# Edge-record buffer layout in DRAM and the clearing of each bucket's last pair of record tiles

A Trainium2 kernel in raw Bass, reviewed for correctness before it was run.

## The reference

~~~python
import numpy as np
import jax
import jax.numpy as jnp
def _softmax(x, axis=-1):
    return jax.nn.softmax(x, axis=axis)
def _gelu(x):
    return jax.nn.gelu(x, approximate=True)
def _silu(x):
    return jax.nn.silu(x)
def _sigmoid(x):
    return jax.nn.sigmoid(x)
def _layernorm(x, axis=-1, eps=1e-05):
    m = jnp.mean(x, axis=axis, keepdims=True)
    v = jnp.var(x, axis=axis, keepdims=True)
    return (x - m) / jnp.sqrt(v + eps)
def _scatter_add(tgt, idx, src, axis=0):
    return tgt.at[idx].add(src)
def _segment_sum(src, seg, n):
    return jax.ops.segment_sum(src, seg, n)
kernel_name = 'mk_gnn_preln_d1_gnn_r32_1899c2'
def setup_inputs(seed: int=0):
    np.random.seed(seed)
    _w = jnp.asarray
    def _rec_inputs():
        import jax
        import jax.numpy as jnp
        _gk = jax.random.key(seed)
        x = -0.0006008 + 1.001 * jax.random.normal(jax.random.fold_in(_gk, 1), (3125, 256), jnp.float32)
        _s = jax.random.randint(jax.random.fold_in(_gk, 2), (25000,), 0, 3125, jnp.int32)
        _d = jax.random.randint(jax.random.fold_in(_gk, 3), (25000,), 0, 3125, jnp.int32)
        _loop = jnp.arange(3125, dtype=jnp.int32)
        src = jnp.concatenate([_s, _d, _loop])
        dst = jnp.concatenate([_d, _s, _loop])
        _o = jnp.argsort(dst, stable=True)
        src = src[_o]
        dst = dst[_o]
        edge_attr_16 = 0.000130101 + 1.00012 * jax.random.normal(jax.random.fold_in(_gk, 11), (53125, 16), jnp.float32)
        return (x, src, dst, edge_attr_16)
    x, src, dst, edge_attr_16 = _rec_inputs()
    def _L0_gnn_setup():
        import jax, jax.numpy as jnp
        import numpy as np
        N, NODE_DIM, EDGE_DIM, HIDDEN, E = (10000, 256, 16, 512, 10000)
        key = jax.random.key(seed)
        ks = jax.random.split(key, 12)
        def lin(kw, kb, fan_in, fan_out):
            bound = 1.0 / np.sqrt(fan_in)
            W = jax.random.uniform(kw, (fan_in, fan_out), jnp.float32, -bound, bound)
            b = jax.random.uniform(kb, (fan_out,), jnp.float32, -bound, bound)
            return (W, b)
        node_features = jax.random.normal(ks[0], (N, NODE_DIM), jnp.float32)
        edge_index = jax.random.randint(ks[1], (2, E), 0, N, jnp.int32)
        edge_features = jax.random.normal(ks[2], (E, EDGE_DIM), jnp.float32)
        mW1, mb1 = lin(ks[3], ks[4], 2 * NODE_DIM + EDGE_DIM, HIDDEN)
        mW2, mb2 = lin(ks[5], ks[6], HIDDEN, NODE_DIM)
        uW1, ub1 = lin(ks[7], ks[8], 2 * NODE_DIM, HIDDEN)
        uW2, ub2 = lin(ks[9], ks[10], HIDDEN, NODE_DIM)
        return {'node_features': node_features, 'edge_index': edge_index, 'edge_features': edge_features, 'mW1': mW1, 'mb1': mb1, 'mW2': mW2, 'mb2': mb2, 'uW1': uW1, 'ub1': ub1, 'uW2': uW2, 'ub2': ub2}
    _L0_gnn_all = _L0_gnn_setup()
    _L0_gnn_in = {k: v for k, v in _L0_gnn_all.items() if k in ('mW1', 'mb1', 'mW2', 'mb2', 'uW1', 'ub1', 'uW2', 'ub2')}
    del _L0_gnn_all
    return {'x': x, 'src': src, 'dst': dst, 'edge_attr_16': edge_attr_16, 'L0_gnn_mW1': _L0_gnn_in['mW1'], 'L0_gnn_mb1': _L0_gnn_in['mb1'], 'L0_gnn_mW2': _L0_gnn_in['mW2'], 'L0_gnn_mb2': _L0_gnn_in['mb2'], 'L0_gnn_uW1': _L0_gnn_in['uW1'], 'L0_gnn_ub1': _L0_gnn_in['ub1'], 'L0_gnn_uW2': _L0_gnn_in['uW2'], 'L0_gnn_ub2': _L0_gnn_in['ub2']}
def reference(x, src, dst, edge_attr_16, L0_gnn_mW1, L0_gnn_mb1, L0_gnn_mW2, L0_gnn_mb2, L0_gnn_uW1, L0_gnn_ub1, L0_gnn_uW2, L0_gnn_ub2):
    import jax
    import jax.numpy as jnp
    def _L0_gnn_ref(node_features, edge_index, edge_features, mW1, mb1, mW2, mb2, uW1, ub1, uW2, ub2):
        import jax, jax.numpy as jnp
        import numpy as np
        N, NODE_DIM, EDGE_DIM, HIDDEN, E = (10000, 256, 16, 512, 10000)
        i_idx = edge_index[0]
        j_idx = edge_index[1]
        node_i = node_features[i_idx]
        node_j = node_features[j_idx]
        msg_input = jnp.concatenate([node_i, node_j, edge_features], axis=-1)
        h = jax.nn.relu(msg_input @ mW1 + mb1)
        messages = h @ mW2 + mb2
        aggregated = jax.ops.segment_sum(messages, i_idx, num_segments=node_features.shape[0])
        update_input = jnp.concatenate([node_features, aggregated], axis=-1)
        u = jax.nn.relu(update_input @ uW1 + ub1)
        updated = u @ uW2 + ub2
        return node_features + updated
    edge_index = jnp.stack([src, dst])
    h = jnp.maximum(_layernorm(x, axis=-1), 0.0)
    x = x + _L0_gnn_ref(h, edge_index, edge_attr_16, L0_gnn_mW1, L0_gnn_mb1, L0_gnn_mW2, L0_gnn_mb2, L0_gnn_uW1, L0_gnn_ub1, L0_gnn_uW2, L0_gnn_ub2)
    return x
_drawn_inputs = setup_inputs
def setup_inputs(seed=0):
    import zlib
    import numpy as np
    out = dict(_drawn_inputs(seed))
    spreads = {}
    factors = {'edge_attr_16': 3.414, 'L0_gnn_mb1': 4.067, 'L0_gnn_ub1': 8.0, 'L0_gnn_ub2': 3.476}
    for name, (base, spread) in spreads.items():
        noise = np.random.default_rng([zlib.crc32(name.encode()), seed]).standard_normal(out[name].shape)
        drawn = base * np.exp(spread * noise) if base else spread * noise
        out[name] = jnp.asarray(drawn.astype(out[name].dtype))
    for name, factor in factors.items():
        out[name] = (out[name] * factor).astype(out[name].dtype)
    return out
~~~

## The kernel before

This version passed the check below.

Parts that the change does not touch are left out, as marked.

~~~python
import concourse.bass as bass
import numpy as np
from concourse import mybir
from contextlib import ExitStack
def gnn_layer_kernel(nc, x, src, dst, edge_attr, mW1, mb1, mW2, mb2, uW1, ub1, uW2, ub2, out):
    f32, f32r, bf16, i32 = mybir.dt.float32, mybir.dt.float32r, mybir.dt.bfloat16, mybir.dt.int32
    ALU = mybir.AluOpType
    ACT = mybir.ActivationFunctionType
    AX = mybir.AxisListType
    ds = bass.ds
    N, D = x.shape
    E, DE = edge_attr.shape
    H = mW1.shape[1]
    NP = 125
    NT = N // NP
    EC = E // NP
    KD = D // 128
    KH = H // 128
    PAIR = 256
    RING = 4
    UNROLL = 16
    NPAIR = (E + NT * (PAIR - 1)) // PAIR
    NPAIR += -(NPAIR - 2 * RING) % UNROLL
    MIN_PAIRS = -(-E // PAIR)
    NTILE = 2 * NPAIR
    BC = EC // NT
    NSLOT = 8
    REC = 2 + NSLOT * DE // 2
    AHEAD = 3
    FIRST = 2
    EPS = 1e-5
    ROUND = 12582912.0
    assert NP * NT == N and NP * EC == E and BC * NT == EC and NT % 2 == 1
    records = nc.dram_tensor("records", (128 * NTILE, REC), f32).ap()
    B_dram = nc.dram_tensor("B_dram", (N, H), f32).ap()
    cnt_dram = nc.dram_tensor("cnt_dram", (NT, NP), f32).ap()
    U_dram = nc.dram_tensor("U_dram", (NT, 128, KH * NP), f32).ap()
    xh_dram = nc.dram_tensor("xh_dram", (NT, NP, D), f32).ap()
    upd_dram = nc.dram_tensor("upd_dram", (KH, 128, H), f32).ap()
    ctx = ExitStack()
    with ctx:
        def sb(name, shape, dt=f32):
            return ctx.enter_context(nc.sbuf_tensor(name, shape, dt))
        def sem(name):
            return ctx.enter_context(nc.semaphore(name))
        def carver(flat):
            used = [0]
            def carve(rows, words):
                used[0] += words
                assert used[0] <= flat.shape[1]
                return flat[0:rows, used[0] - words:used[0]]
            return carve
        w_in = sb("w_in", [128, KH, H])
        w_src, w_dst = w_in[:, 0:KD, :], w_in[:, KD:KH, :]
        w_upd = w_in
        w_node = sb("w_node", [128, KD, H])
        w_out = w_node[:, :, :].rearrange("p k (a d) -> p (k a) d", d=D)
        w_edge = sb("w_edge", [128, H], bf16)
        q_upd = sb("q_upd", [128, KH])
        mb2_cols = sb("mb2_cols", [128, KD])
        iota1 = sb("iota1", [128, 128])
        iotab = sb("iotab", [128, 128], bf16)
        part1 = sb("part1", [128, 1])
        ident = sb("ident", [128, 128])
        identb = sb("identb", [128, 128], bf16)
        ones = sb("ones", [128, 128])
        epsc = sb("epsc", [128, 1])
        pair_bucket = sb("pair_bucket", [1, NPAIR], i32)
        last_pair = sb("last_pair", [1, NT], i32)
        S = sb("S", [128, NT, H])
        S_flat = S[:, :, :].rearrange("p t w -> p (t w)")
        carve = carver(S_flat)
        x_all = carve(NP, NT * D).rearrange("p (t d) -> p t d", d=D)
        cnt_sb = carve(NP, NT)
        cntT_sb = carve(NT, NP)
        zero_from = NT * D + NT + NP
        src_i = carve(NP, EC).bitcast(i32)
        dst_i = carve(NP, EC).bitcast(i32)
        place = carve(NP, EC).bitcast(i32)
        place_f = carve(NP, EC)
        local1 = carve(NP, EC)
        bucket = carve(NP, EC)
        small = carve(NP, 6 * NT).rearrange("p (k a) -> p k a", a=NT)
        small_i = carve(NP, NT).bitcast(i32)
        pair_iota = carve(NT, NPAIR)
        ended = carve(NT, NPAIR)
        ends_diag = carve(NT, NT)
        bias1 = carve(1, 2 * H)
        bias_out = carve(1, D)
        ub2_rows = carve(NP, D)
        before = carve(NP, NP)
        we = [carve(DE, H)] + [carve(DE, H // 2).bitcast(bf16) for _ in range(3)]
        mid = sb("mid", [128, RING * 2 * H])
        g = mid[:, :].rearrange("p (r u h) -> p r u h", r=RING, u=2)
        carve = carver(mid[:, :])
        zero = carve(128, 8 * REC)
        recb_f = carve(NP, 2 * BC * REC)
        recb = recb_f.rearrange("p (r c w) -> p r c w", r=2, c=BC)
        recb_i = recb_f.bitcast(i32).rearrange("p (r c w) -> p r c w", r=2, c=BC)
        recb_bf = recb_f.bitcast(bf16).rearrange("p (r c w) -> p r c w", r=2, c=BC)
        row_i = carve(NP, 2 * BC).bitcast(i32).rearrange("p (r c) -> p r c", r=2)
        upd_sb = [carve(128, H)]
        ea = carve(NP, 2 * BC * DE).rearrange("p (r c d) -> p r c d", r=2, c=BC)
        carve = carver(mid[:, :])
        S_t = carve(NP, H)
        ST = carve(128, KH * 128).rearrange("p (c n) -> p c n", n=128)
        o_sb = carve(NP, D)
        U_t = carve(128, 2 * KH * NP).rearrange("p (b n) -> p b n", b=2)
        rec = sb("rec", [128, RING * 2 * REC])
        rec_i = rec[:, :].bitcast(i32).rearrange("p (r u w) -> p r u w", r=RING, u=2)
        rec_bf = rec[:, :].bitcast(bf16).rearrange("p (r u w) -> p r u w", r=RING, u=2)
        hot_b = rec[0:NP, 0:(BC * NT + 1) // 2].bitcast(bf16)[:, 0:BC * NT].rearrange("p (c a) -> p c a", a=NT)
        selb = sb("selb", [128, RING, 2, 128], bf16)
        upd_sb.append(selb[:, :, :, :].rearrange("p r u n -> p (r u n)").bitcast(f32))
        eT = sb("eT", [128, 2, 2, 128], bf16)
        hid = sb("hid", [128, 2, H])
        hT = hid[:, 0, 0:KD * 128].rearrange("p (k n) -> p k n", n=128)
        stat = hid[0:NP, 0, KD * 128:KD * 128 + 16]
        h_t = hid[0:NP, 1, 0:D]
        def sharing(name, *sets):
            for tensors in sets:
                with ExitStack() as one:
                    yield [one.enter_context(nc.sbuf_tensor(*t)) for t in tensors]
            sb(name, [128, max(sum(int(np.prod(shape[1:])) for _, shape, _ in tensors) for tensors in sets)])
        (run_t, hot_t), (A_hi, A_lo), (late,) = sharing(
            "kept1", (("run_t", [NP, NT * EC], f32), ("hot_t", [NP, NT * EC], f32)),
            (("A_hi", [NP, NT, H], f32r), ("A_lo", [NP, NT, H], f32r)),
            (("late", [128, 2 * NT * H], f32),))
        run_f, hot_f = run_t[:, :], hot_t[:, :]
        run = run_f.rearrange("p (a c) -> p a c", c=EC)
        hot = hot_f.rearrange("p (a c) -> p a c", c=EC)
        carve = carver(late[:, :])
        U_all = carve(128, NT * KH * NP)
        xh_all = carve(NP, NT * D)
        cnt_rows = carve(128, N)
        (tiles,), (sel, selT, hid_hi, hid_lo) = sharing(
            "kept2", (("tiles", [128, (4 + KD) * H], f32),),
            (("sel", [128, 2, 2, 128], f32r), ("selT", [128, 2, 2, 128], f32r),
             ("hid_hi", [128, 2, H], f32r), ("hid_lo", [128, 2, H], f32r)))
        B_sb = tiles[0:NP, 0:H]
        U_sb = tiles[:, H:H + KH * NP]
        hot_n = tiles[0:NP, 2 * H:2 * H + (BC * NP + 1) // 2].bitcast(bf16)[:, 0:BC * NP].rearrange(
            "p (c n) -> p c n", n=NP)
        w_agg = tiles[:, 0:KD * H].rearrange("p (k h) -> p k h", k=KD)
        w_msg2 = tiles[:, KD * H:4 * H].rearrange("p (k d) -> p k d", d=D)
        m2T = tiles[:, 4 * H:].rearrange("p (k h) -> p k h", k=KD)
        ps = ctx.enter_context(nc.psum_tensor("ps", [128, 8, 512], f32))
# ... lines 148 to 154 left out
        zeroed = [sem(f"zeroed{share}") for share in range(3)]
        tail_zeroed, last_pair_set = sem("tail_zeroed"), sem("last_pair_set")
        chain = sem("chain")
        counts_set, counts_summed, order_done = sem("counts_set"), sem("counts_summed"), sem("order_done")
# ... lines 159 to 163 left out
        hT_done, B_done, A_done, U_done = sem("hT_done"), sem("B_done"), sem("A_done"), sem("U_done")
        hT_set, B_set, A_hi_set, A_lo_set, U_set = (sem("hT_set"), sem("B_set"), sem("A_hi_set"), sem("A_lo_set"),
                                                    sem("U_set"))
        B_stored, U_stored, S_zeroed = sem("B_stored"), sem("U_stored"), sem("S_zeroed")
        xh_stored = [sem(f"xh_stored{r}") for r in range(2)]
        rec_loaded = [sem(f"rec_loaded{r}") for r in range(RING)]
        gathered = [[sem(f"gathered{r}_{u}") for u in range(2)] for r in range(RING)]
        selb_set, transposed, lhs_set = sem("selb_set"), sem("transposed"), sem("lhs_set")
        lo_set = sem("lo_set")
        z_done, z_summed, hid_set, pair_done, S_added = (sem("z_done"), sem("z_summed"), sem("hid_set"),
                                                         sem("pair_done"), sem("S_added"))
        upd_loaded = sem("upd_loaded")
        late_loaded = [sem(f"late_loaded{b}") for b in range(2)]
        m2T_done, m2T_set, upd_done, upd_set = sem("m2T_done"), sem("m2T_set"), sem("upd_done"), sem("upd_set")
        cnt_set, cntT_done, cntT_set = sem("cnt_set"), sem("cntT_done"), sem("cntT_set")
        ub2_done, q_set = sem("ub2_done"), sem("q_set")
        upd_stored = [sem(f"upd_stored{b}") for b in range(2)]
        S_t_set, ST_done, ST_set, node_step = sem("S_t_set"), sem("ST_done"), sem("ST_set"), sem("node_step")
        u_done, u_summed, u_set = sem("u_done"), sem("u_summed"), sem("u_set")
        o_done, o_set, o_stored = sem("o_done"), sem("o_set"), sem("o_stored")
        nop_engines = []
        block = ctx.enter_context(nc.Block())
        def wait(eng, s, n):
            if isinstance(n, int):
                if n > 0:
                    eng.wait_ge(s, n)
            else:
                eng.wait_ge(s, n)
                if eng in nop_engines:
                    eng.nop(nofuse=True)
        def over_blocks(eng, step):
            for t in range(3):
                step(t, t % 2, t // 2)
            with eng.Fori(1, NT // 2 - 1) as i:
                step(2 * i + 1, 1, i)
                step(2 * i + 2, 0, i + 1)
            for t in range(NT - 2, NT):
                step(t, t % 2, t // 2)
        def next_build(build, t, r, n):
            if isinstance(t, int) and t < 2:
                build(t + 2, r, 1)
            elif not (isinstance(t, int) and t in (2, NT - 1)):
                build(t + 1, 1 - r, n + r)
        def over_pairs(eng, step):
            for j in range(RING):
                step(j, j, 0)
            with eng.Fori(0, (NPAIR - 2 * RING) // UNROLL) as i:
                for s in range(UNROLL):
                    step(UNROLL * i + RING + s, s % RING, UNROLL // RING * i + 1 + s // RING)
            for j in range(NPAIR - RING, NPAIR):
                step(j, j % RING, j // RING)
        def is_last(j, n):
            return isinstance(j, int) and j >= n
        rec_v = records.rearrange("(p c) w -> p (c w)", c=NTILE)
        SHARES = (0, (NT + 2) // 3, (NT + 3) // 2, NT)
        def zero_last_pairs(eng, share):
            eng.wait_ge(last_pair_set, 1)
            eng.wait_ge(tail_zeroed, 16)
            with eng.Fori(SHARES[share], SHARES[share + 1]) as a:
                k = eng.value_load(last_pair[0:1, ds(a, 1)], min_val=0, max_val=NPAIR - 1)
                eng.dma_start(rec_v[:, ds(2 * REC * k, 2 * REC)], zero[:, 0:2 * REC]).then_inc(zeroed[share], 16)
        @block.sync
        def _(sp):
            nop_engines.append(sp)
            sp.dma_start(src_i, src.rearrange("(p c) -> p c", c=EC)).then_inc(ids_loaded, 16)
            sp.dma_start(dst_i, dst.rearrange("(p c) -> p c", c=EC)).then_inc(ids_loaded, 16)
            ea_v = edge_attr.rearrange("(p b c) d -> p b (c d)", b=NT, c=BC)
            for r in range(2):
                sp.dma_start(ea[:, r, :, :].rearrange("p c d -> p (c d)"), ea_v[:, r, :]).then_inc(ea_loaded[r], 16)
            sp.wait_ge(zero_set, 1)
            sp.dma_start(rec_v[:, 2 * REC * MIN_PAIRS:].rearrange("p (b w) -> p b w", w=2 * REC),
                         zero[:, 0:2 * REC].rearrange("p (o w) -> p o w", o=1).to_broadcast(
                             [128, NPAIR - MIN_PAIRS, 2 * REC])).then_inc(tail_zeroed, 16)
            for w, m in ((w_agg, uW1[D:2 * D, :]), (w_msg2, mW2)):
                sp.dma_start(w, m.rearrange("(k p) h -> p k h", p=128)).then_inc(w3_loaded, 16)
            for k in range(KD):
                sp.dma_start(mb2_cols[:, k:k + 1], mb2[k * 128:(k + 1) * 128].rearrange("(p o) -> p o", o=1)
                             ).then_inc(w3_loaded, 16)
            for w, m in ((w_src, mW1[0:D, :]), (w_dst, mW1[D:2 * D, :]), (w_node[:, :, :], uW1[0:D, :])):
                sp.dma_start(w, m.rearrange("(k p) h -> p k h", p=128)).then_inc(w_loaded, 16)
            for row, b in ((bias1[:, 0:H], mb1), (bias1[:, H:2 * H], ub1), (bias_out, ub2)):
                sp.dma_start(row, b.rearrange("(o h) -> o h", o=1)).then_inc(w_loaded, 16)
            sp.dma_start(we[0], mW1[2 * D:2 * D + DE, :]).then_inc(we_loaded, 16)
            sp.dma_start(x_all, x.rearrange("(t p) d -> p t d", p=NP)).then_inc(x_loaded, 16)
            zero_last_pairs(sp, 0)
            def load_edges(t, r, n):
                if not (isinstance(t, int) and t < 2):
                    wait(sp, rec_built, t - 1)
                    sp.dma_start(ea[:, r, :, :].rearrange("p c d -> p (c d)"),
                                 ea_v[:, ds(t, 1), :].rearrange("p b w -> p (b w)")).then_inc(ea_loaded[r], 16)
                if isinstance(t, int) and t == 2:
                    sp.wait_ge(we_split, 1)
                    for k in range(NSLOT):
                        sp.dma_start(w_edge[k * DE:(k + 1) * DE, :], we[1 + k % 3]).then_inc(we_placed, 16)
            over_blocks(sp, load_edges)
            sp.wait_ge(U_done, NT)
            sp.wait_ge(hot_used, NT)
            sp.wait_ge(cntT_set, 1)
            sp.dma_start(cnt_dram[:, :], cntT_sb).then_inc(cnt_stored, 16)
            for r in range(2):
                sp.wait_ge(scattered[r], 16 * BC * (NT // 2 + 1 - r))
            def load_records(j, s, n):
                wait(sp, transposed, j - RING + 1)
                wait(sp, z_summed, 2 * (j - RING + 1))
                sp.dma_start(rec[:, s * 2 * REC:(s + 1) * 2 * REC],
                             rec_v[:, ds(2 * REC * j, 2 * REC)]).then_inc(rec_loaded[s], 16)
            over_pairs(sp, load_records)
            for b in range(2):
                sp.wait_ge(upd_stored[b], 16 * (KH // 2))
            sp.dma_start(w_upd[:, :, :], upd_dram.rearrange("k p h -> p k h")).then_inc(upd_loaded, 16)
            sp.dma_start(w_out, uW2.rearrange("(k p) h -> p k h", p=128)).then_inc(upd_loaded, 16)
            sp.wait_ge(z_done, 2 * NPAIR)
            for r in range(2):
                sp.wait_ge(xh_stored[r], 16 * (NT // 2 + 1 - r))
            sp.wait_ge(U_stored, 16 * NT)
            sp.wait_ge(cnt_stored, 16)
            def load_late(t, r, n):
                wait(sp, late_loaded[r], 48 * n)
                sp.dma_start(U_all[:, ds(KH * NP * t, KH * NP)], U_dram[ds(t, 1), :, :].rearrange("t p n -> p (t n)")
                             ).then_inc(late_loaded[r], 16)
                sp.dma_start(xh_all[:, ds(D * t, D)], xh_dram[ds(t, 1), :, :].rearrange("t p d -> p (t d)")
                             ).then_inc(late_loaded[r], 16)
                sp.dma_start(cnt_rows[:, ds(NP * t, NP)], cnt_dram[ds(t, 1), :].to_broadcast([128, NP])
                             ).then_inc(late_loaded[r], 16)
            over_blocks(sp, load_late)
        @block.gpsimd
        def _(pool):
            nop_engines.append(pool)
            nc.gpsimd.memset(zero, 0.0).then_inc(zero_set, 1)
            for out_ap, pattern, base, mult in ((iota1[:, :], [[1, 128]], 1, 0), (part1[:, :], [[0, 1]], 1, 1),
                                                (pair_iota, [[1, NPAIR]], 0, 0)):
                nc.gpsimd.iota(out_ap, pattern=pattern, base=base, channel_multiplier=mult,
                               allow_small_or_imprecise_dtypes=True).then_inc(iota_set, 1)
            zero_last_pairs(pool, 2)
# ... lines 298 to 320 left out
        def _(act):
# ... lines 322 to 332 left out
            def rest(t, r):
                wait(act, A_done, t + 1)
                a.copy(A_hi[:, ds(t, 1), :], ps[0:NP, 2:3, :]).then_inc(A_hi_set, 1)
                wait(act, U_done, t + 1)
                wait(act, U_stored, 16 * t)
                a.copy(U_sb, ps[:, 3, 0:KH * NP]).then_inc(U_set, 1)
                wait(act, U_set, t + 1)
                act.dma_start(U_dram[ds(t, 1), :, :].rearrange("t p n -> p (t n)"), U_sb).then_inc(U_stored, 16)
                wait(act, xh_set, 2 * t + 2)
                act.dma_start(xh_dram[ds(t, 1), :, :].rearrange("t p d -> p (t d)"),
                              x_all[:, ds(t, 1), :].rearrange("p t d -> p (t d)")).then_inc(xh_stored[r], 16)
            def step(t, r, n):
                next_build(build, t, r, n)
# ... lines 346 to 356 left out
                wait(act, B_set, t + 1)
                act.dma_start(B_dram.rearrange("(t p) h -> p t h", p=NP)[:, ds(t, 1), :],
                              B_sb.rearrange("p (t h) -> p t h", t=1)).then_inc(B_stored, 16)
            build(0, 0, 0)
# ... lines 361 to 381 left out
            def pair(j, s, n):
                if not is_last(j, NPAIR - 1):
                    evacuate(j + 1, (s + 1) % 2)
                wait(act, selb_set, j + 1)
# ... lines 386 to 393 left out
            evacuate(0, 0)
            over_pairs(act, pair)
            def evacuate_sums(t):
                wait(act, ST_done, t + 1)
                wait(act, u_done, t)
                a.copy(ST[:, :, 0:NP], ps[:, 0, :].rearrange("p (c n) -> p c n", n=128)[:, :, 0:NP]).then_inc(ST_set, 1)
            def store(t):
                wait(act, o_set, t + 1)
                act.dma_start(out.rearrange("(t p) d -> p t d", p=NP)[:, ds(t, 1), :],
                              o_sb.rearrange("p (t d) -> p t d", t=1)).then_inc(o_stored, 16)
            def finish(t, r, n):
                if not is_last(t, NT - 1):
                    evacuate_sums(t + 1)
                wait(act, u_summed, t + 1)
                wait(act, o_done, t - 1)
                a.activation(U_t[:, r, :], U_all[:, ds(KH * NP * t, KH * NP)], ACT.Relu).then_inc(u_set, 1)
                if not (isinstance(t, int) and t == 0):
                    store(t - 1)
            evacuate_sums(0)
            over_blocks(act, finish)
            store(NT - 1)
            act.wait_ge(o_stored, 16 * NT)
        @block.vector
        def _(dve):
            v = nc.vector
            steps = [0]
            def link(ins):
                steps[0] += 1
                ins.then_inc(chain, 1)
                dve.wait_ge(chain, steps[0])
            dve.wait_ge(zero_set, 1)
            dve.wait_ge(iota_set, 3)
            dve.wait_ge(ids_loaded, 32)
            link(v.tensor_copy(local1, src_i))
            link(v.tensor_scalar(bucket, local1, 1.0 / NP, -(NP // 2) / NP, ALU.mult, ALU.add))
            link(v.tensor_scalar_add(bucket, bucket, ROUND))
            link(v.tensor_scalar_add(bucket, bucket, -ROUND))
            cols0, cum, cnt, pairs, ends, base = (small[:, k, :] for k in range(6))
            link(v.tensor_scalar_add(cols0, iota1[0:NP, 0:NT], -1.0))
            link(v.tensor_tensor(hot, bucket.rearrange("p (o c) -> p o c", o=1).to_broadcast([NP, NT, EC]),
                                 cols0.rearrange("p (a o) -> p a o", o=1).to_broadcast([NP, NT, EC]), ALU.is_equal))
            v.tensor_scalar(before, iota1[0:NP, 0:NP], part1[0:NP, :], None, ALU.is_gt)
            v.memset(epsc[:, :], EPS)
            v.memset(ones[:, :], 1.0)
            link(v.tensor_tensor_scan(run_f, hot_f, hot_f, 0.0, ALU.add, ALU.max))
            link(v.tensor_copy(cum, run[:, :, EC - 1:EC].rearrange("p a o -> p (a o)")))
            link(v.tensor_copy(cnt[:, 0:1], cum[:, 0:1]))
            v.tensor_tensor(cnt[:, 1:NT], cum[:, 1:NT], cum[:, 0:NT - 1], ALU.subtract).then_inc(counts_set, 1)
            v.tensor_copy(iotab[:, :], iota1[:, :])
            for m in (ident, identb):
                v.tensor_scalar(m[:, :], iota1[:, :], part1[:, :], None, ALU.is_equal)
            link(v.tensor_scalar_add(local1, local1, 1.0))
            v.scalar_tensor_tensor(local1, bucket, -float(NP), local1, ALU.mult, ALU.add).then_inc(const_set, 1)
            dve.wait_ge(counts_summed, 1)
            tot_ps, bef_ps = ps[0:NP, 0, 0:NT], ps[0:NP, 1, 0:NT]
            link(v.tensor_scalar_add(small_i, tot_ps, float(PAIR - 1)))
            link(v.tensor_scalar(small_i, small_i, 8, None, ALU.logical_shift_right))
            link(v.tensor_copy(pairs, small_i))
            link(v.tensor_tensor_scan(ends, pairs, pairs, 0.0, ALU.add, ALU.max))
            v.tensor_scalar(last_pair[:, :], ends[0:1, :], -1.0, 0.0, ALU.add, ALU.max).then_inc(last_pair_set, 1)
            link(v.tensor_tensor(base, ends, pairs, ALU.subtract))
            link(v.scalar_tensor_tensor(base, base, float(PAIR), bef_ps, ALU.mult, ALU.add))
            v.tensor_scalar_add(base, base, -1.0).then_inc(order_started, 1)
            dve.wait_ge(order_started, 1)
            link(v.tensor_tensor(base[:, 1:NT], base[:, 1:NT], cum[:, 0:NT - 1], ALU.subtract))
            def places(c0, c1):
                c, w = slice(c0, c1), c1 - c0
                link(v.tensor_tensor(run[:, :, c], run[:, :, c],
                                     base.rearrange("p (a o) -> p a o", o=1).to_broadcast([NP, NT, w]), ALU.add))
                link(v.tensor_tensor(run[:, :, c], run[:, :, c], hot[:, :, c], ALU.mult))
                link(v.tensor_reduce(place_f[:, c], run[:, :, c].rearrange("p a c -> p c a"), AX.X, ALU.add))
                link(v.tensor_copy(src_i[:, c], place_f[:, c]))
                link(v.tensor_scalar(place[:, c], src_i[:, c], 127, None, ALU.bitwise_and))
                link(v.tensor_scalar(src_i[:, c], src_i[:, c], 7, None, ALU.logical_shift_right))
                link(v.scalar_tensor_tensor(place[:, c], place[:, c], float(NTILE), src_i[:, c], ALU.mult, ALU.add))
            places(0, FIRST * BC)
            def ended_buckets():
                link(v.tensor_tensor(ends_diag, ends[0:NT, :], ident[0:NT, 0:NT], ALU.mult))
                link(v.tensor_reduce(ends_diag[:, 0:1], ends_diag, AX.X, ALU.add))
                v.tensor_scalar(ended, pair_iota, ends_diag[:, 0:1], None, ALU.is_ge).then_inc(ended_set, 1)
            def split_edge_weights():
                dve.wait_ge(we_loaded, 16)
                link(v.tensor_copy(we[1], we[0]))
                link(v.tensor_tensor(we[0], we[0], we[1], ALU.subtract))
                link(v.tensor_copy(we[2], we[0]))
                v.tensor_tensor(we[3], we[0], we[2], ALU.subtract).then_inc(we_split, 1)
            def build(t, r, n):
                slots = recb_bf[:, r, :, 4:].rearrange("p c (k d) -> p c k d", d=DE)
                e = ea[:, r, :, :]
                wait(dve, scattered[r], 16 * BC * n)
                cols = ds(BC * t, BC)
                v.tensor_copy(recb_i[:, r, :, 0], dst_i[:, cols])
                v.tensor_copy(recb[:, r, :, 1], local1[:, cols])
                v.tensor_copy(row_i[:, r, :], place[:, cols])
                wait(dve, e1_set, t + 1)
                v.tensor_tensor(e, e, slots[:, :, 0, :], ALU.subtract).then_inc(r1_set, 1)
                wait(dve, e2_set, t + 1)
                v.tensor_tensor(
                    slots[:, :, 6:8, :], e.rearrange("p c (o d) -> p c o d", o=1).to_broadcast([NP, BC, 2, DE]),
                    slots[:, :, 3:4, :].to_broadcast([NP, BC, 2, DE]), ALU.subtract).then_inc(rec_built, 1)
            def low_A(t):
                wait(dve, A_hi_set, t + 1)
                v.tensor_tensor(A_lo[:, ds(t, 1), :], ps[0:NP, 2:3, :], A_hi[:, ds(t, 1), :].bitcast(f32),
                                ALU.subtract).then_inc(A_lo_set, 1)
            def step(t, r, n):
                next_build(build, t, r, n)
                if isinstance(t, int) and t == 0:
                    split_edge_weights()
                else:
                    low_A(t - 1)
                cols = ds(BC * t, BC)
                if isinstance(t, int) and t == 0:
                    dve.wait_ge(upd_done, KH)
                    dve.wait_ge(x_loaded, 16)
                    dve.wait_ge(ub2_done, 1)
                    dve.wait_ge(buckets_counted, 1)
                    link(v.tensor_copy(ub2_rows, ps[0:NP, 7, 0:D]))
                    v.tensor_copy(pair_bucket[:, :], ps[0:1, 6, 0:NPAIR]).then_inc(order_done, 1)
                if not (isinstance(t, int) and t < 2):
                    wait(dve, xh_stored[r], 16 * n)
                    v.tensor_copy(x_all[:, ds(t - 2, 1), :], zero[0:NP, 0:D].rearrange("p (t d) -> p t d", t=1))
                xt = x_all[:, ds(t, 1), :].rearrange("p t d -> p (t d)")
                v.bn_stats(stat[:, 0:6], xt).then_inc(norm_step, 1)
                wait(dve, norm_step, 3 * t + 1)
# ... lines 518 to 522 left out
                wait(dve, hT_done, t)
                v.tensor_scalar(h_t, xt, stat[:, 6:7], stat[:, 9:10], ALU.subtract, ALU.mult).then_inc(h_set, 1)
                wait(dve, h_set, 2 * t + 1)
                v.tensor_scalar_max(h_t, h_t, 0.0).then_inc(h_set, 1)
                wait(dve, h_set, 2 * t + 2)
                v.tensor_tensor(xt, xt, h_t, ALU.add).then_inc(xh_set, 1)
                wait(dve, xh_set, 2 * t + 1)
                v.tensor_tensor(xt, xt, ub2_rows, ALU.add).then_inc(xh_set, 1)
                wait(dve, hot_used, t)
                v.tensor_tensor(hot_b, bucket[:, cols].rearrange("p (c o) -> p c o", o=1).to_broadcast([NP, BC, NT]),
                                cols0.rearrange("p (o a) -> p o a", o=1).to_broadcast([NP, BC, NT]), ALU.is_equal)
                v.tensor_tensor(hot_n, local1[:, cols].rearrange("p (c o) -> p c o", o=1).to_broadcast([NP, BC, NP]),
                                iota1[0:NP, 0:NP].rearrange("p (o n) -> p o n", o=1).to_broadcast([NP, BC, NP]),
                                ALU.is_equal).then_inc(hot_set, 1)
            build(0, 0, 0)
            build(1, 1, 0)
# ... lines 539 to 556 left out
            def one_hots(j, s, n):
# ... lines 558 to 560 left out
                v.tensor_tensor(selb[:, s, :, :], iotab[:, :].rearrange("p (o n) -> p o n", o=1).to_broadcast([128, 2, 128]),
                                rec_bf[:, s, :, 3:4].to_broadcast([128, 2, 128]), ALU.is_equal).then_inc(selb_set, 1)
            def bucket_of(j):
                return v.value_load(pair_bucket[0:1, ds(j, 1)], min_val=0, max_val=NT - 1)
            def add_sums(j, s, k):
                row = S[0:NP, ds(k, 1), :].rearrange("p t w -> p (t w)")
                wait(dve, pair_done, j + 1)
                wait(dve, S_added, j)
                v.tensor_tensor(row, row, S_ps[s % 2], ALU.add).then_inc(S_added, 1)
            def pair(j, s, n):
                first = isinstance(j, int) and j == 0
                k = None if first else bucket_of(j - 1)
                for u in range(2):
                    wait(dve, gathered[s][u], 16 * n + 16)
                    wait(dve, z_done, 2 * j + u + 1)
                    v.tensor_tensor(g[:, s, u, :], z_ps[:, u, :], g[:, s, u, :], ALU.add).then_inc(z_summed, 1)
                if not first:
                    add_sums(j - 1, (s - 1) % RING, k)
                if not is_last(j, NPAIR - AHEAD):
                    one_hots(j + AHEAD, (s + AHEAD) % RING, n + (s + AHEAD) // RING)
                wait(dve, hid_set, 2 * j + 2)
                v.scalar_tensor_tensor(hid_lo[:, s % 2, :], g[:, s, 1, :], 0.0, hid_hi[:, s % 2, :].bitcast(f32),
                                       ALU.max, ALU.subtract).then_inc(lo_set, 1)
            for j in range(AHEAD):
                one_hots(j, j, 0)
            over_pairs(dve, pair)
            add_sums(NPAIR - 1, RING - 1, bucket_of(NPAIR - 1))
            dve.wait_ge(S_added, NPAIR)
            dve.wait_ge(hid_set, 2 * NPAIR)
            dve.wait_ge(lo_set, NPAIR)
            def stage(t):
                wait(dve, ST_done, t)
                v.tensor_copy(S_t, S[0:NP, ds(t, 1), :].rearrange("p t w -> p (t w)")).then_inc(S_t_set, 1)
            def output(t):
                wait(dve, o_done, t + 1)
                wait(dve, o_stored, 16 * t)
                v.tensor_tensor(o_sb, ps[0:NP, 4, 0:D], xh_all[:, ds(D * t, D)], ALU.add).then_inc(o_set, 1)
            def finish(t, r, n):
                if not is_last(t, NT - 1):
                    stage(t + 1)
                wait(dve, late_loaded[r], 48 * n + 48)
                for c in range(KH):
                    U = U_all[:, ds(KH * NP * t + c * NP, NP)]
                    last = v.scalar_tensor_tensor(U, cnt_rows[:, ds(NP * t, NP)], q_upd[:, c:c + 1], U,
                                                  ALU.mult, ALU.add)
                last.then_inc(node_step, 1)
                wait(dve, node_step, t + 1)
                wait(dve, u_done, t + 1)
                U = U_all[:, ds(KH * NP * t, KH * NP)]
                v.tensor_tensor(U, ps[:, 3, 0:KH * NP], U, ALU.add).then_inc(u_summed, 1)
                if not (isinstance(t, int) and t == 0):
                    output(t - 1)
# ... lines 613 to 616 left out
        def _(pe):
# ... lines 618 to 643 left out
            pe.wait_ge(ended_set, 1)
            mm(ps[0:1, 6, 0:NPAIR], ones[0:NT - 1, 0:1], ended[0:NT - 1, :], start=True, stop=True
               ).then_inc(buckets_counted, 1)
            def step(t, r, n):
# ... lines 648 to 691 left out
            def pre_relu(j, s, u, k):
# ... lines 693 to 695 left out
                for n, part in enumerate((A_hi, A_lo)):
                    mm(z_ps[:, u, :], selT[0:NP, b, u, :], part[:, ds(k, 1), :].rearrange("p t h -> p (t h)"),
                       start=n == 0, stop=False)
                mm(z_ps[:, u, :], eT[:, b, u, :], w_edge[:, :], start=False, stop=True).then_inc(z_done, 1)
# ... lines 700 to 709 left out
            def pair(j, s, n):
                first = isinstance(j, int) and j == 0
                k = nc.tensor.value_load(pair_bucket[0:1, ds(j, 1)], min_val=0, max_val=NT - 1)
                if not (isinstance(j, int) and j < 2):
                    sums(j - 2, (s - 2) % RING, 1)
                pre_relu(j, s, 0, k)
                if not is_last(j, NPAIR - 1):
                    transposes(j + 1, (s + 1) % RING)
                if not first:
# ... lines 719 to 722 left out
            over_pairs(pe, pair)
            sums(NPAIR - 2, RING - 2, 1)
            for u in range(2):
                sums(NPAIR - 1, RING - 1, u)
            pe.wait_ge(upd_loaded, 32)
            def transpose_sums(t):
# ... lines 729 to 756 left out
_INS = ['x', 'src', 'dst', 'edge_attr_16', 'L0_gnn_mW1', 'L0_gnn_mb1', 'L0_gnn_mW2', 'L0_gnn_mb2', 'L0_gnn_uW1',
        'L0_gnn_ub1', 'L0_gnn_uW2', 'L0_gnn_ub2']
def kernel(**inputs):
# ... lines 760 to 765 left out
    for name in _INS:
        a = _np.ascontiguousarray(inputs[name])
        arrays[f"in_{name}_dram"] = a
        args.append(nc.dram_tensor(f"in_{name}_dram", a.shape, _mybir.dt.from_np(a.dtype), kind="ExternalInput").ap())
    shape = inputs['x'].shape
    args.append(nc.dram_tensor("out_dram", shape, _mybir.dt.float32, kind="ExternalOutput").ap())
# ... lines 772 to 775 left out
~~~

## The change

Each bucket's last pair of record tiles must be zeroed before the scatter, because its tail slots may stay unfilled. A bucket without edges has no pair of its own, so the change gives each bucket a private spare pair behind the NPAIR real ones and sends an empty bucket's clearing there. The buffer grows by NT pairs, and the bulk clearing of the tail stays limited to the real pairs. Three vector instructions compute the target pair as `ends - 1`, or as `NPAIR + a` when bucket `a` has no pair.

~~~diff
--- before.py
+++ after.py
@@ -21,9 +21,9 @@
     UNROLL = 16
     NPAIR = (E + NT * (PAIR - 1)) // PAIR
     NPAIR += -(NPAIR - 2 * RING) % UNROLL
     MIN_PAIRS = -(-E // PAIR)
-    NTILE = 2 * NPAIR
+    NTILE = 2 * (NPAIR + NT)
     BC = EC // NT
     NSLOT = 8
     REC = 2 + NSLOT * DE // 2
     AHEAD = 3
@@ -84,8 +84,9 @@
         small_i = carve(NP, NT).bitcast(i32)
         pair_iota = carve(NT, NPAIR)
         ended = carve(NT, NPAIR)
         ends_diag = carve(NT, NT)
+        to_spare = carve(1, NT)
         bias1 = carve(1, 2 * H)
         bias_out = carve(1, D)
         ub2_rows = carve(NP, D)
         before = carve(NP, NP)
@@ -219,9 +220,9 @@
         def zero_last_pairs(eng, share):
             eng.wait_ge(last_pair_set, 1)
             eng.wait_ge(tail_zeroed, 16)
             with eng.Fori(SHARES[share], SHARES[share + 1]) as a:
-                k = eng.value_load(last_pair[0:1, ds(a, 1)], min_val=0, max_val=NPAIR - 1)
+                k = eng.value_load(last_pair[0:1, ds(a, 1)], min_val=0, max_val=NPAIR + NT - 1)
                 eng.dma_start(rec_v[:, ds(2 * REC * k, 2 * REC)], zero[:, 0:2 * REC]).then_inc(zeroed[share], 16)
         @block.sync
         def _(sp):
             nop_engines.append(sp)
@@ -230,9 +231,9 @@
             ea_v = edge_attr.rearrange("(p b c) d -> p b (c d)", b=NT, c=BC)
             for r in range(2):
                 sp.dma_start(ea[:, r, :, :].rearrange("p c d -> p (c d)"), ea_v[:, r, :]).then_inc(ea_loaded[r], 16)
             sp.wait_ge(zero_set, 1)
-            sp.dma_start(rec_v[:, 2 * REC * MIN_PAIRS:].rearrange("p (b w) -> p b w", w=2 * REC),
+            sp.dma_start(rec_v[:, 2 * REC * MIN_PAIRS:2 * REC * NPAIR].rearrange("p (b w) -> p b w", w=2 * REC),
                          zero[:, 0:2 * REC].rearrange("p (o w) -> p o w", o=1).to_broadcast(
                              [128, NPAIR - MIN_PAIRS, 2 * REC])).then_inc(tail_zeroed, 16)
             for w, m in ((w_agg, uW1[D:2 * D, :]), (w_msg2, mW2)):
                 sp.dma_start(w, m.rearrange("(k p) h -> p k h", p=128)).then_inc(w3_loaded, 16)
@@ -449,9 +450,12 @@
             link(v.tensor_scalar_add(small_i, tot_ps, float(PAIR - 1)))
             link(v.tensor_scalar(small_i, small_i, 8, None, ALU.logical_shift_right))
             link(v.tensor_copy(pairs, small_i))
             link(v.tensor_tensor_scan(ends, pairs, pairs, 0.0, ALU.add, ALU.max))
-            v.tensor_scalar(last_pair[:, :], ends[0:1, :], -1.0, 0.0, ALU.add, ALU.max).then_inc(last_pair_set, 1)
+            link(v.scalar_tensor_tensor(to_spare, cols0[0:1, :], NPAIR + 1.0, ends[0:1, :], ALU.add, ALU.subtract))
+            link(v.scalar_tensor_tensor(to_spare, pairs[0:1, :], 0.0, to_spare, ALU.is_equal, ALU.mult))
+            v.scalar_tensor_tensor(last_pair[:, :], ends[0:1, :], -1.0, to_spare, ALU.add, ALU.add
+                                   ).then_inc(last_pair_set, 1)
             link(v.tensor_tensor(base, ends, pairs, ALU.subtract))
             link(v.scalar_tensor_tensor(base, base, float(PAIR), bef_ps, ALU.mult, ALU.add))
             v.tensor_scalar_add(base, base, -1.0).then_inc(order_started, 1)
             dve.wait_ge(order_started, 1)
~~~

## The check

The check is the build for the chip, then a run in the instruction-level simulator with its race detector on. The run must end, and the outputs must be finite and agree with the reference within bounds. The ways it can end:

A. it passes
B. a data race: two accesses to the same memory (SBUF, PSUM or DRAM) that nothing orders, a PSUM bank conflict among them
C. a semaphore race: a wait that different increments can meet, or an increment or clear that is not ordered with a wait and can change what the wait sees
D. deadlock or hang: instructions wait on each other for ever, whether the build finds the cycle, the simulator stops, or the run times out
E. NaN or inf turns up in an output or on the way
F. wrong values: finite, but they differ from the reference by more than the check allows
G. a read of memory that was never written or still holds another tile's data, or an access out of bounds
H. the build refuses the kernel: no space, an operand or instruction that the hardware rules do not allow, or a check of the builder such as low-precision accumulation
I. the chip stops the program with an error

## The review, before the run

Sizes: N=3125, E=53125, NT=25, EC=425, BC=17, REC=66. NPAIR = 59500//256 = 232, and 224 is already a multiple of UNROLL. MIN_PAIRS is 208. NTILE goes from 464 to 514.

**Index arithmetic.**
- `cols0` holds 0..24, since `iota1` starts at 1.
- The first new instruction gives `a + 233 - ends`. The operand order matches the existing `scalar_tensor_tensor(local1, bucket, -float(NP), local1, ...)`.
- The second multiplies by `pairs == 0`.
- The third gives `ends - 1` for a bucket with pairs and `a + 232` for an empty one, so values lie in 0..256.
- All are small integers and exact in fp32. The float-to-i32 write into `last_pair` was already done by the old instruction.

**Bounds of the clearing DMA.** At k=256 the slice is 33792..33924, and a row of `rec_v` is 514*66 = 33924 words. The new `max_val=NPAIR + NT - 1` is exactly 256. It fits with nothing to spare.

**Record placement.** `float(NTILE)` in `places` and `c=NTILE` in `rec_v` move together, so a record still lands at partition `place & 127`, tile `place >> 7`. The largest used row is 127*514+463 = 65741. The Trainium skill's VectorE page calls integers exact below 2^24 on that engine, so the row number survives.

**Crossing 65536 rows.** The row number now exceeds 16 bits. `row_i` and `place` are i32 views throughout. The scatter lines are not shown, so this place deserves the least trust.

**DMA steps.** The partition step of `rec_v` grows from 30624 to 33924 elements, past 32767. The 16-bit `step_elem` on the Trainium skill's SBUF page concerns engine operands. Existing SP DMAs already step 65536 elements through DRAM (`mW1[0:D, :]` as `(k p) h -> p k h`).

**Coverage of reads.** `load_records` reads pairs 0..231.
- Pairs 208..231 are cleared by the bounded tail DMA, whose shape stays [128, 24, 132].
- Bucket-final pairs are cleared individually, and other used pairs are filled by the scatter.
- The total of pairs is at least 208, so no read pair is left unwritten.
- Spare pairs 232..256 stay unwritten unless a bucket is empty, and are never read.

**SBUF space.** The `S_flat` carver holds 12800 words. Its running total is 9764 after `ends_diag`, 9789 after `to_spare`, 11450 after `before` and 12730 after `we`, so its assert holds. The later pieces shift by 25 words and remain 4-byte aligned. A matmul already reads `ended` at the odd word offset 9507, so odd offsets are not new.

**Ordering on the vector engine.**
- Both writes of `to_spare` go through `link`, so each completes before its reader starts. `ends`, `pairs` and `cols0` were linked earlier.
- The third instruction is unlinked, but only `value_load` consumes `last_pair`, after `wait_ge(last_pair_set, 1)`. The following instruction writes `base`, which is disjoint.
- `to_spare` lies in the part of `S` that is cleared later. Its last read is in the instruction that also reads `ends` from that region, as its predecessor did. Whatever orders the clearing after that read covers both.

**Semaphores.** `link` counts its own steps, so two more links keep `chain` consistent. `last_pair_set` still gets one increment. `zeroed[share]` gets the same number, over shares 0..9, 9..14 and 14..25. `tail_zeroed` still gets 16. No new cross-engine wait exists, so no cycle can form.

**DRAM writes.** Every clearing DMA waits for `tail_zeroed` first, and `last_pair` values are now distinct, even with empty buckets. With about 2125 edges per bucket, no bucket should be empty here. The lines ordering the scatter after the clearing are not shown, and the change does not touch them.

**Builder rules.** All SBUF inputs of the new instructions start at partition 0. The operations are a compare, add, subtract and multiply, with no bitwise mixing and no PSUM operand.

Chances: A 0.93, B 0.015, C 0.005, D 0.005, E 0.005, F 0.01, G 0.01, H 0.015, I 0.005.
Forecast: A.

## The result

The version passed the check.

## Which parts matter

Each of these was run through the same check:

- the change without its part at lines 25 to 25 (from `NTILE = 2 * NPAIR`) of the kernel before: was refused by the build ("IndexError: For AP AP { tensor: Py(0x7f0acc672a20), offset: Int(0), ap: BoxedI64Pairs([[30624, 128], [1, 30624]]), const_val: None, runtime_checks: RuntimeChecks(None), dep_tracking_offset: None }, index DynSlice(start=RuntimeValue(val=BinaryOp(left=RuntimeValue(val=RegisterHandle(name="SP_tmp_load_last_pair_77", engine=SP), min_val=0, max_val=256, guaranteed_mod_val=0, out_of_modulus=1), right=RuntimeValue(val=132, min_val=132, max_val=132, guaranteed_mod_val=0, out_of_modulus=132), op=mult), min_val=0, max_val=33792, guaranteed_mod_val=0, out_of_modulu")
- the change without its part at lines 234 to 234 (from `sp.dma_start(rec_v[:, 2 * REC * MIN_PAIRS:].rearrange("p (b w) -> p b `) of the kernel before: was refused by the build ("AssertionError: in_.size() = 405504, out.size() = 827904 in_.shape = (128, 24, 132), out.shape = (128, 49, 132) /   line 776, in kernel: gnn_layer_kernel(nc, *args) /   line 226, in gnn_layer_kernel: @block.sync")
- the change without its part at lines 453 to 453 (from `v.tensor_scalar(last_pair[:, :], ends[0:1, :], -1.0, 0.0, ALU.add, ALU`) of the kernel before: passed the check

## Why

**What the run exercised.** The inputs append `_loop = jnp.arange(3125, ...)` to `src`, and buckets are formed from `src_i` in groups of 125 nodes. Every bucket therefore holds at least 125 edges, so `pairs` is at least 1 for each of the 25 buckets. The mask `ALU.is_equal` against 0.0 gives 0 everywhere, `to_spare` ends as zero, and `last_pair` equals `ends - 1` as before. The run without the part at line 453 also passed, which fits: the old formula gives the same values on this data. The path that sends an empty bucket to a spare pair was not taken.

**The bound of the clearing DMA.** `max_val=NPAIR + NT - 1` is 256, so the slice in `zero_last_pairs` can start at 256 * 132 = 33792 and end at 33924. A row of `rec_v` is now 514 * 66 = 33924 words, an exact fit. Without the part at line 25 a row stays at 30624 words, and the build refuses the slice with "IndexError", naming `max_val=256` and `max_val=33792`. The builder judges the declared range, not the values that arise, so this part is needed although no spare pair is used.

**The bulk clear.** The tail write needs equal sizes on both sides. The source is `[128, NPAIR - MIN_PAIRS, 2 * REC]`, that is (128, 24, 132). With the wider buffer an open-ended slice would cover 257 - 208 = 49 pairs. The run without the part at line 234 was refused with "in_.size() = 405504, out.size() = 827904". The new end `2 * REC * NPAIR` restores 24 pairs.

**Record placement.** `places` multiplies by `float(NTILE)`, and `rec_v` is viewed with `c=NTILE`. Both follow the one constant, so writer and reader agree on the layout. The largest row for a real pair is 127 * 514 + 463 = 65741, where the old maximum was 127 * 464 + 463 = 59391. Rows from 65536 up are partition 127, tile 258 onward. Some of them hold records, because 53125 edges occupy at least 208 pairs, or 416 tiles, and at most 25 of the occupied pairs are not full. The values agreed with the reference, so the index path carries numbers above 16 bits in the simulator. A literal 464 left in `places` would have split writer from reader (not run).

**Reads of unwritten records.** `load_records` covers pairs 0 to 231. The used pairs number at least 208. Pairs after the used ones fall inside the cleared 208 to 231, each bucket's final pair is cleared by itself, and the remaining pairs are full. `load_records` does not reach pairs 232 to 256.

**Order on the vector engine.** The two writes of `to_spare` go through `link`, which waits on `chain`. The third instruction raises `last_pair_set` once, and each clearing loop waits on it before `value_load`. Without `link` on the second instruction, nothing would order its write before the third one's read (not run).

**Space.** `to_spare` takes the `S_flat` carver from 12705 to 12730 of 12800 words, and the assert in `carve` holds.

**What is not settled.** For an empty bucket that follows a non-empty one, the old code would give two buckets the same pair, so that unordered DMAs clear the same DRAM bytes. An empty first bucket would get pair 0, which is cleared twice if another bucket's last pair is pair 0 or if a second leading bucket is empty. The formula gives such a bucket `NPAIR + a`, distinct from all others. That follows from the arithmetic; no run above shows it. Leaving `max_val` at its old value was not run either.

## On a chip

The spare-pair path was not taken in the simulator, so a chip run on these inputs would not test it either; this rests on the code. Several clearing DMAs share each `zeroed[share]`, and the Trainium skill's page "DMA: Bandwidth & Descriptors" says that only the full count shows that all data has landed; the waits on these semaphores are in lines left out.

## The review in hindsight

The forecast of A was right. The deciding steps were the exact fit of 33924 words against `max_val`, the unchanged [128, 24, 132] shape of the tail clear, and the shared use of `NTILE` in `places` and `rec_v`. The two refused runs confirm the first two with the same numbers.

One step was weaker than it could be. "With about 2125 edges per bucket, no bucket should be empty here" argues from an average. The inputs prove it: the self-loops in `_loop` give every bucket at least 125 edges. With that, it follows that `to_spare` is always zero and that the three new instructions cannot change a value in this check.

The concern about rows above 65535 was fair, since the scatter lines are left out, and the passing run answers it for the simulator.

## What to carry to other kernels

When a buffer grows, list every slice that was open-ended or bounded by its old size: here both the row length and the end of the bulk clear had to move, and the build refused the kernel when either was left out. A builder may check a runtime index by its declared `max_val`, so a bound that is raised needs a buffer that covers it even if the large values never occur. When a change guards a special case, check whether the test inputs can reach it; a pass with the guard removed shows that the check did not need it.
